# A change to a kernel

A Trainium2 kernel in raw Bass. Each change is traced through the code before it is run; then its result is given, and at the end why.

## The inputs

From the reference program:

~~~python
kernel_name = 'mk_decoder_preln_d2_seqx_r8_d6f03a'
~~~

The reference program's inputs, by name, type and shape:

~~~text
x: float32 [32, 56, 128]
ctx_1024: float32 [32, 1500, 128]
L0_attn_Wq: float32 [128, 128]
L0_attn_Wk: float32 [128, 128]
L0_attn_Wv: float32 [128, 128]
L0_attn_rel_table: float32 [255, 16]
L0_attn_gamma: float32 [128]
L0_attn_beta: float32 [128]
L0_xattn_Wq: float32 [128, 1024]
L0_xattn_bq: float32 [1024]
L0_xattn_Wk: float32 [128, 1024]
L0_xattn_bk: float32 [1024]
L0_xattn_Wv: float32 [128, 1024]
L0_xattn_bv: float32 [1024]
L0_xattn_Wo: float32 [1024, 128]
L0_xattn_bo: float32 [128]
L0_ffn_Wg: float32 [128, 8]
L0_ffn_W1: float32 [8, 128, 512]
L0_ffn_b1: float32 [8, 512]
L0_ffn_W2: float32 [8, 512, 128]
L0_ffn_b2: float32 [8, 128]
L1_attn_k1: float32 [16, 128]
L1_attn_k2: float32 [16, 128]
L1_attn_k3: float32 [16, 128]
L1_attn_a1: float32 [16, 64, 1]
L1_attn_a2: float32 [16, 64, 1]
L1_attn_b1: float32 [16, 64, 1]
L1_attn_b2: float32 [16, 64, 1]
L1_attn_c: float32 [16, 64, 1]
L1_attn_value_weight: float32 [16, 128, 64]
L1_attn_output_weight: float32 [16, 128, 64]
L1_xattn_Wq: float32 [128, 128]
L1_xattn_Wk: float32 [128, 128]
L1_xattn_Wv: float32 [128, 128]
L1_xattn_Wo: float32 [128, 128]
L1_ffn_shared_gate: float32 [256, 128]
L1_ffn_shared_up: float32 [256, 128]
L1_ffn_shared_down: float32 [128, 256]
L1_ffn_gate_w: float32 [8, 128, 256]
L1_ffn_up_w: float32 [8, 128, 256]
L1_ffn_down_w: float32 [8, 256, 128]
L1_ffn_router_w: float32 [8, 128]
L1_ffn_routing_bias: float32 [8]
~~~

## The kernel

This version passes the check below. Parts that the changes do not touch are left out, as marked.

~~~python
import numpy as np
import concourse.bass as bass
from contextlib import ExitStack
from concourse import mybir
ALU = mybir.AluOpType
ACT = mybir.ActivationFunctionType
F32 = mybir.dt.float32
BF16 = mybir.dt.bfloat16
F16 = mybir.dt.float16
I32 = mybir.dt.int32
U32 = mybir.dt.uint32
AX = mybir.AxisListType.X
B, S, D, H = 32, 56, 128, 16
NT = 16
# ... lines 15 to 29 left out
    def wait_ge(self, sem, n):
        if self.had.get(id(sem), 0) < n:
            self.had[id(sem)] = n
            self.e.wait_ge(sem, n)
class Signal:
    def __init__(self, sem, base, step):
        self.sem, self.base, self.step = sem, base, step
# ... lines 37 to 44 left out
def decoder(nc, a, out):
    with ExitStack() as ctx:
# ... lines 47 to 49 left out
        def signal(name, total, step=1, over=None):
            name = over or name
            if name not in sems:
                sems[name] = [ctx.enter_context(nc.semaphore(name)), 0]
            s = Signal(sems[name][0], sems[name][1], step)
            sems[name][1] += total * step
            return s
        ps = ctx.enter_context(nc.psum_tensor("ps", [128, 8, 512], F32))
        XR = sb("XR", [128, NT, D])
        ident = sb("ident", [128, 128])
# ... lines 60 to 71 left out
        def mem(n, dt=F32):
            w = n if dt == F32 else (n + 1) // 2
            place["used"] += w
            assert place["used"] <= ARENA_WORDS, place["used"]
            o = place["used"] - w if place["low"] else ARENA_WORDS - place["used"]
            v = ARENA[:, o:o + w]
            return v if dt == F32 else v.bitcast(dt)
# ... lines 79 to 113 left out
        def ln_turn(e, w, k, t, bk, free):
# ... lines 115 to 118 left out
            e.transpose(ps[:, bk, 0:128], ln_row(k, t)[0], ident[:, :]).then_inc(ln(TURN, k, t)[0], 1)
            free[bk] = ln(OUT, k, t)
        def ln_copy(e, w, k, t, bk):
            w.wait_ge(*ln(TURN, k, t))
            e.copy(XT[k % 2][:, 128 * t:128 * t + 128], ps[:, bk, 0:128]).then_inc(ln(OUT, k, t)[0], 1)
# ... lines 124 to 129 left out
        def final_pe(e, w, k, t, free, banks=(7, 7)):
# ... lines 131 to 139 left out
        free = [None] * 8
        tabled, p2_exp = signal("tabled", 1), signal("p2_exp", 1)
        def first_sp(e, w):
            xv = a["x"].rearrange("(t h) s d -> h s t d", h=2)
            for n in range(4):
                sl = slice(4 * n, 4 * n + 4)
# ... lines 146 to 148 left out
                if n == 0:
                    e.dma_start(ident[:, :], a["c_ident"]).then_inc(id_in.sem, 16)
# ... lines 151 to 154 left out
        def l0_attn():
# ... lines 156 to 179 left out
            doubled, v_mm, v_cp = signal("doubled", 8), signal("v_mm", 8), signal("v_cp", 8)
# ... lines 181 to 193 left out
            def load(e, w):
                for n, dst in (("Wq", wq), ("Wk", wk), ("Wv", wv)):
                    e.dma_start(dst, a["L0_attn_" + n]).then_inc(w_in.sem, 16)
                for n, dst in (("gamma", gam), ("beta", bet)):
                    e.dma_start(dst, a["L0_attn_" + n].rearrange("(o d) -> o d", o=1).broadcast_to([128, 128])) \
# ... lines 199 to 202 left out
                for ap, f, lo, hi in rel_parts:
                    src = bass.AP(rt.tensor, (6 - ap) * 16 + 56 * (lo - 16 * ap), [[56, hi - lo], [112, 8], [1, 56]])
                    e.dma_start(relb[lo - 56 * f:hi - 56 * f, :, f, :], src).then_inc(rel_in.sem, 16)
            def prep_pool(e, w):
                e.memset(bT[0:112, :, :], 0.0).then_inc(bias_zero.sem, 1)
            def pe(e, w):
                def scores(t):
# ... lines 210 to 214 left out
                    for r in range(2):
                        rows = slice(64 * r, 64 * r + 64)
                        for b in range(2):
                            c = 64 * (2 * t + b)
                            m = e.matmul(ps[64 * b:64 * b + 64, b0 + r, 0:448], qT[rows, c:c + 64],
                                         Km[rows, t % 2, b].rearrange("p h k -> p (h k)"), start=True, stop=True)
                    m.then_inc(scored.sem, 1)
                    free[b0] = free[b0 + 1] = shifted(t + 1)
                def project(n):
                    w.wait_ge(*w_in(3))
                    w.wait_ge(*ln_out(0, 4 * n + 3))
                    sl = slice(512 * n, 512 * n + 512)
# ... lines 227 to 231 left out
                    for v in (2 * n, 2 * n + 1):
# ... lines 233 to 239 left out
                        m.then_inc(v_mm.sem, 1)
                        free[bk] = v_cp(v + 1)
                for n in range(5):
# ... lines 243 to 245 left out
                    if n == 4:
                        w.wait_ge(*rel_in(len(rel_parts)))
                        for half in range(2):
                            bk = 2 + half
                            w.wait_ge(*free[bk])
                            for i in range(4):
                                m = e.transpose(ps[0:112, bk, 56 * i:56 * i + 56],
                                                relb[0:56, 4 * half + i].rearrange("p f k -> p (f k)"), ident[0:56, 0:56])
# ... lines 254 to 258 left out
                for t in range(NT + 5):
                    if t + 1 < NT:
                        scores(t + 1)
                    if t == 1:
                        w.wait_ge(*v_cp(8))
# ... lines 264 to 273 left out
                    if 0 <= u < NT:
                        w.wait_ge(*exped(u + 1))
                        for q in range(2):
                            bk = at["P", u, q]
                            w.wait_ge(*free[bk])
                            for k in range(4):
                                pr = 4 * q + k
                                m = e.transpose(ps[0:112, bk, 128 * k:128 * k + 128],
                                                E[:, u % 3, 2 * pr:2 * pr + 2, :].rearrange("p h k -> p (h k)"), ident[:, :])
# ... lines 283 to 300 left out
            def dve(e, w):
                for n in range(6):
# ... lines 303 to 313 left out
                    if n >= 2:
                        w.wait_ge(*par_in(1))
                        for v in (2 * n - 4, 2 * n - 3):
                            w.wait_ge(*v_mm(v + 1))
                            e.tensor_tensor(Vb[0:112, 4 * v:4 * v + 4, :, 0:16],
                                            ps[0:112, 4 + v % 4, :].rearrange("p (b c n) -> p b c n", b=4, c=8),
                                            pm[0:112].rearrange("p (c n) -> p c n", c=8).unsqueeze(1)
                                            .broadcast_to([112, 4, 8, 16]), ALU.mult).then_inc(v_cp.sem, 1)
# ... lines 322 to 370 left out
            def act(e, w):
                for n in range(5):
# ... lines 373 to 375 left out
                    if n:
                        b0 = 2
                        sl = slice(512 * n - 512, 512 * n)
                        w.wait_ge(*q_mm(n))
                        e.copy(qT[:, sl], ps[:, b0, :]).then_inc(q_cp.sem, 1)
                        w.wait_ge(*k_mm(n))
                        e.copy(kT[:, sl], ps[:, b0 + 1, :]).then_inc(k_cp.sem, 1)
                for t in range(NT + 5):
                    if t == 1:
                        for g in range(4):
                            w.wait_ge(*base_mm(g + 1))
                            e.copy(base[:, :, 2 * g:2 * g + 2, :].rearrange("p t c n -> p c t n"),
                                   ps[:, 4 + g, :].rearrange("p (c t n) -> p c t n", c=2, t=NT)).then_inc(base_cp.sem, 1)
                    u = t - 1
                    if 0 <= u < NT:
                        for q in range(2):
# ... lines 392 to 394 left out
                            e.copy(PT[0:112, u % 2, 4 * q:4 * q + 4, :],
# ... lines 396 to 403 left out
            def pool(e, w):
# ... lines 405 to 412 left out
                for n in range(5):
# ... lines 414 to 416 left out
                    if n:
                        for v in (2 * n - 2, 2 * n - 1):
                            w.wait_ge(*ln_out(0, 2 * v + 1))
                            if v >= 2:
                                w.wait_ge(*v_mm(v - 1))
# ... lines 422 to 450 left out
        def l0_xattn():
# ... lines 452 to 480 left out
            v_mm, v_cp = signal("v_mm", B), signal("v_cp", B)
# ... lines 482 to 486 left out
            def load(e, w):
                for dst, src in loads:
                    e.dma_start(dst, src).then_inc(xw_in.sem, 16)
# ... lines 490 to 492 left out
            def prep_dve(e, w):
# ... lines 494 to 496 left out
                e.tensor_copy(idb, ident[:, :]).then_inc(consts.sem, 1)
                e.tensor_copy(bvr, bv.unsqueeze(2).broadcast_to([128, 8, 128])).then_inc(bv_wide.sem, 1)
            def pe_queries(e, w, j):
                p, hf = divmod(j, 2)
                x = xT[:, 256 * p:256 * p + 256].rearrange("p (b s) -> p b s", s=64)[:, :, 0:56]
                w.wait_ge(*ln_out(1, 2 * p + 1))
                for c in range(4):
                    w.wait_ge(*free[Q_BANK + c // 2])
                    m = e.matmul(ps[:, Q_BANK + c // 2, 224 * (c % 2):224 * (c % 2) + 224],
                                 wq[:, 128 * (4 * hf + c):128 * (4 * hf + c) + 128], x, start=True, stop=True)
                m.then_inc(q_mm.sem, 1)
                free[Q_BANK] = free[Q_BANK + 1] = q_cp(j + 1)
            def pe_keys(e, w, j):
                p, hf = divmod(j, 2)
                for c in range(4):
                    w.wait_ge(*free[K_BANK + c // 2])
                    m = e.matmul(ps[:, K_BANK + c // 2, 224 * (c % 2):224 * (c % 2) + 224],
                                 wk[:, 128 * (4 * hf + c):128 * (4 * hf + c) + 128], ck[:, 4 * p:4 * p + 4, :], start=True, stop=True)
                m.then_inc(k_mm.sem, 1)
                free[K_BANK] = free[K_BANK + 1] = k_cp(j + 1)
            def pe_values(e, w, t):
                wr = wv.rearrange("p (c r d) -> p r c d", c=8, r=2)
                for b in range(2):
# ... lines 520 to 523 left out
                    m.then_inc(v_mm.sem, 1)
                    free[V_BANK + b] = v_cp(2 * t + b + 1)
# ... lines 526 to 538 left out
            def pe(e, w):
                queries, keys, values = (lambda t, f=f: f(e, w, t) for f in (pe_queries, pe_keys, pe_values))
                def scores(t):
# ... lines 542 to 548 left out
                    for c in range(8):
                        i = (pair + c // 4) % 3
                        for b in range(2):
                            n = 56 * (2 * (t % 2) + b)
                            for r in range(2):
                                rows = slice(64 * r, 64 * r + 64)
                                m = e.matmul(ps[64 * b:64 * b + 56, r ^ b, 56 * c:56 * c + 56], qT[rows, i, c % 4, n:n + 56],
                                             kT[rows, i, c % 4, n:n + 56], start=False, stop=True, skip_group_check=True)
                    m.then_inc(scored.sem, 1)
                    free[0] = free[1] = shifted(t + 1)
                def turn(t):
                    w.wait_ge(*divided(t + 1))
                    for g in range(2):
                        w.wait_ge(*free[T_BANK + g])
                        for k in range(4):
                            m = e.transpose(ps[:, T_BANK + g, 128 * k:128 * k + 128],
                                            E[:, t % 3, 4 * g + k].rearrange("p r k -> p (r k)"), ident[:, :])
                        m.then_inc(turned.sem, 1)
                        free[T_BANK + g] = p_cp(2 * t + g + 1)
                def apply(t):
                    w.wait_ge(*v_cp(2 * t + 2))
# ... lines 570 to 610 left out
            def dve_half(e, w, j, dst, bank, bias, mm, cp):
# ... lines 612 to 614 left out
                e.tensor_tensor(dst[:, j % 3].rearrange("p (g c) n -> p g c n", g=2),
# ... lines 616 to 661 left out
            def act_values(e, w, t):
                if t >= 2:
                    w.wait_ge(*applied(t - 1))
                for b in range(2):
                    w.wait_ge(*v_mm(2 * t + b + 1))
                    e.copy(V[0:120, t % 2, b, :], ps[0:120, V_BANK + b, :]).then_inc(v_cp.sem, 1)
            def front_act(e, w):
                act_values(e, w, 0)
                w.wait_ge(*xb_mm(1))
                e.copy(xb, ps[:, 0, 0:128]).then_inc(xb_cp.sem, 1)
            def act(e, w):
                early = stages[2].parts["early_act"]
                for t in range(NT + 1):
                    if 1 <= t <= NT:
                        for g in range(2):
# ... lines 677 to 679 left out
                            e.copy(PT[:, 4 * g:4 * g + 4, :], ps[:, T_BANK + g, :].rearrange("p (k n) -> p k n", k=4)) \
# ... lines 681 to 686 left out
                    if 1 <= t <= NT:
                        for b in range(2):
# ... lines 689 to 691 left out
                            e.copy(CT[:, :, 64 * b:64 * b + 64], ps[:, C_BANK + b, :].rearrange("p (c n) -> p c n", c=8)) \
# ... lines 693 to 698 left out
            def pool(e, w):
# ... lines 700 to 703 left out
                for t in range(NT + 1):
# ... lines 705 to 724 left out
                    if t + 1 < NT:
                        w.wait_ge(*v_mm(2 * t + 4))
# ... lines 727 to 734 left out
        def l0_ffn():
# ... lines 736 to 759 left out
            tri = mem(128)
# ... lines 761 to 782 left out
            loads += [(rec[:, :, 1024:1028], a[p + "b1"].rearrange("e f c -> f e c")),
                      (rec[:, :, 1028:1156], a[p + "b2"].unsqueeze(0).broadcast_to([128, 8, 128])),
                      (rev, a["c_rev"]), (val, a["c_valid"]), (tri, a["c_tristrict"]), (pad[0], a["c_pad0"]), (pad[1], a["c_pad1"]),
# ... lines 786 to 795 left out
            scattered = [signal("scattered%d" % c, 2 * (b - a), 16) for c, (a, b) in enumerate(SPLIT)]
            xs_in = [signal("xs_in%d" % d, 2, 16, over=o) for d, o in enumerate(("rel_in", "xw_in", "id_in"))]
            x_turn, x_cp, w_cp = signal("x_turn", len(groups), over="doubled"), signal("x_cp", len(groups), over="base_cp"), signal("w_cp", NI)
            up_mm, gated, down_mm, y_cp = (signal(n, c) for n, c in (("up_mm", NI), ("gated", 4 * NI), ("down_mm", NI), ("y_cp", NI)))
            y_out = [signal("y_out%d" % r, (NI + 7 - r) // 8, 16, over=o) for r, o in
                     enumerate(("x_in0", "x_in1", "x_in2", "x_in3", "w_in", "gb_in", "head_in", "par_in"))]
# ... lines 802 to 806 left out
            def load(e, w):
                for dst, src in loads:
                    e.dma_start(dst, src).then_inc(f0_in.sem, 16)
# ... lines 810 to 814 left out
            def load_slots(e, w, c):
                w.wait_ge(*scattered[c](2 * (SPLIT[c][1] - SPLIT[c][0])))
                w.wait_ge(*tabled(1))
                for d, (lo, hi) in enumerate(parts_of[c]):
# ... lines 819 to 822 left out
            def early_sp(e, w):
                q = "L1_attn_"
                row = lambda n: a[q + n].rearrange("(o n) -> o n", o=1).broadcast_to([128, 1024])
                for dst, n in ((rowA[:, 0:1024], "a1"), (rowA[:, 1024:], "a2"), (rowB[:, 0:1024], "b1"), (rowB[:, 1024:], "b2"),
                               (rowC, "c")):
                    e.dma_start(dst, row(n)).then_inc(rows_in.sem, 16)
# ... lines 829 to 869 left out
            def turn_slots(e, w, g):
# ... lines 871 to 874 left out
                for i in range(n):
                    m = e.transpose(ps[:, bk, 128 * i:128 * i + 128], XSB[:, k + i], ident[:, :])
# ... lines 877 to 1111 left out
            def early_dve(e, w, t, at):
# ... lines 1113 to 1118 left out
                if t == 1:
                    w.wait_ge(*f0_in(len(loads)))
                    e.tensor_copy(trib, tri).then_inc(tri_cast.sem, 1)
# ... lines 1122 to 1148 left out
            def copy_slots(e, w, g):
# ... lines 1150 to 1155 left out
                e.copy(XST[:, g % 3, 0:128 * n], ps[:, bk, 0:128 * n]).then_inc(x_cp.sem, 1)
            def hide(e, w, i):
                w.wait_ge(*up_mm(i + 1))
                if i >= 2:
                    w.wait_ge(*down_mm(i - 1))
                for c in range(4):
                    e.activation(hT[:, i % 2, c, :], ps[:, i % 2, 128 * c:128 * c + 128], ACT.Gelu,
                                 bias=WT[:, i % NW, 1024 + c:1025 + c], scale=1.0).then_inc(gated.sem, 1)
            def gate(e, w, c):
                lo, hi = SPLIT[c]
                w.wait_ge(*sel(NSEL * c + 3))
                e.activation(G[:, lo:hi], G[:, lo:hi], ACT.Exp, bias=0.0, scale=1.0).then_inc(gate_exp.sem, 1)
            def early_act(e, w, t, at):
                if at == "exped" and t == 11:
                    gate(e, w, 0)
                if at == "last" and t == 7:
                    w.wait_ge(*angle(6))
                    e.activation(rowB, rowB, ACT.Sin, bias=0.0, scale=1.0).then_inc(sine.sem, 1)
                if at == "last" and t == 10:
                    w.wait_ge(*angle(8))
                    e.activation(PP[:, 16:32], PP[:, 16:32], ACT.Exp, bias=0.0, scale=1.0).then_inc(p2_exp.sem, 1)
                if at == "last" and t == NT - 1:
                    copy_slots(e, w, 0)
                    copy_slots(e, w, 1)
                    hide(e, w, 0)
                if at == "exped" and t == NT:
                    hide(e, w, 1)
            def act(e, w):
                for i in range(2, NI + 1):
                    if i < NI:
                        hide(e, w, i)
                    for g in turned_at(i):
                        copy_slots(e, w, g)
                    if i == 2:
                        ln_copy(e, w, 2, NT - 1, 5)
                    if i == 4:
                        gate(e, w, 1)
                    if i in norm_at:
                        w.wait_ge(*routed(2))
                        ln_copy(e, w, 3, norm_at[i], 5)
                stages[3].parts["front_act"](e, w)
            def scatter(e, w, c, n):
                lo, hi = SPLIT[c]
                t, k = divmod(n, 2)
                w.wait_ge(*blank_in(4))
                w.wait_ge(*ln(NX, 2, lo + t))
                w.wait_ge(*sel(NSEL * c + 26))
                e.indirect_dma_start(XS[c], bass.IndirectOffsetOnAxis(IDX[:, lo + t, k:k + 1], 0), XN[:, lo + t, :], None) \
                    .then_inc(scattered[c].sem, 16)
            def gather(e, w, t):
                c, j = divmod(t, 8)
                w.wait_ge(*blank_in(4))
                w.wait_ge(*routed(2))
                for mark in chunk_out(c):
                    w.wait_ge(*mark)
                if c:
                    w.wait_ge(*combined(t - 8))
                for k in range(2):
                    e.indirect_dma_start(xT[:, 256 * j + 128 * k:256 * j + 128 * k + 128], None, YS[c],
                                         bass.IndirectOffsetOnAxis(IDX[:, t, k:k + 1], 0)).then_inc(gathered[j].sem, 16)
            def early_pool(e, w, t, place):
                n = 5 * (t - 12) + place
                if t >= 12 and n < 16:
                    scatter(e, w, 0, n)
            def pool(e, w):
                for n in range(16):
                    scatter(e, w, 1, n)
                for j in range(10):
                    if j >= 2:
                        ln_power(e, w, 3, j - 2)
                    if j < 8:
                        gather(e, w, j)
            return Stage(load=load, prep_pool=prep_pool, early_sp=early_sp, early_pe=early_pe, early_dve=early_dve, early_act=early_act,
                         early_pool=early_pool, sp=sp, pe=pe, dve=dve, act=act, pool=pool, gather=gather, combine=combine,
                         combined=combined, late=lambda: [g(4) for g in gathered], words=place["used"],
                         end=lambda: [y_cp(NI), down_mm(NI), gated(4 * NI), kept(11), w_cp(NI)] + chunk_out(1))
        def l1_attn():
            vw = mem(1024)
            ow = mem(1024).rearrange("p (c n) -> p c n", c=8)
            k3 = mem(48)
            tri = mem(128)
            P1, P2 = PP[:, 0:16], PP[:, 16:32]
# ... lines 1238 to 1247 stand in the diff
                     (tri, a["c_tri"])]
            a1_in = signal("a1_in", len(loads), 16)
# ... lines 1250 to 1255 stand in the diff
            h16 = lambda v: v.rearrange("p (h k) -> p h k", h=16)
            wide = lambda v: v.unsqueeze(2).broadcast_to([128, 16, 64])
            def load(e, w):
                for dst, src in loads:
                    e.dma_start(dst, src).then_inc(a1_in.sem, 16)
            Z_BANK, X_BANK = 2, 7
            F_AT = ((3, 0), (2, 128))
            def factors(e, w, t):
                g, i = divmod(t, 8)
                bk, o = F_AT[g]
                w.wait_ge(*ln_out(3, t))
                if i == 0 and free[bk]:
                    w.wait_ge(*free[bk])
                m = e.matmul(ps[:, bk, o + 48 * i:o + 48 * i + 48], xT[:, 128 * t:128 * t + 128], k3, start=True, stop=True)
                if i == 7:
                    m.then_inc(z_mm.sem, 1)
                    free[bk] = z_step(3 * g + 2)
            def project(e, w, t):
                lhs = xT[:, 128 * t:128 * t + 128]
                w.wait_ge(*ln_out(3, t))
                for bk in range(2):
                    if free[bk]:
# ... lines 1278 to 1284 stand in the diff
                zg = z[:, 8 * g:8 * g + 8]
                w.wait_ge(*tabled(1))
                w.wait_ge(*z_mm(g + 1))
                e.tensor_tensor(zg[:, :, 0:16], zs[:, :, 0:16], P1.unsqueeze(1).broadcast_to([128, 8, 16]), ALU.add) \
                    .then_inc(z_step.sem, 1)
                e.tensor_scalar(zg[:, :, 16:48], zs[:, :, 16:48], 20.0, -20.0, ALU.min, ALU.max).then_inc(z_step.sem, 1)
                w.wait_ge(*z_step(3 * g + 1))
                e.tensor_scalar(zg[:, :, 0:16], zg[:, :, 0:16], 20.0, -20.0, ALU.min, ALU.max).then_inc(z_step.sem, 1)
            def exponent(e, w, g):
                w.wait_ge(*z_step(3 * g + 3))
                e.activation(z[:, 8 * g:8 * g + 8], z[:, 8 * g:8 * g + 8], ACT.Exp, bias=0.0, scale=1.0).then_inc(z_exp.sem, 1)
            def values_out(e, w, t):
                if t >= 2:
# ... lines 1298 to 1304 stand in the diff
                diag, more = zg[:, :, 16:32], zg[:, :, 32:48]
                s = 6 * g
                w.wait_ge(*z_exp(g + 1))
                w.wait_ge(*p2_exp(1))
                e.tensor_tensor(more, more, P2.unsqueeze(1).broadcast_to([128, 8, 16]), ALU.mult).then_inc(d_step.sem, 1)
                w.wait_ge(*d_step(s + 1))
                w.wait_ge(*runz_mm(g + 1))
                e.tensor_tensor(dg, ps[:, Z_BANK, 0:128].rearrange("p (t n) -> p t n", t=8), more, ALU.mult) \
                    .then_inc(d_step.sem, 1)
                w.wait_ge(*d_step(s + 2))
                e.tensor_tensor(dg, dg, diag, ALU.add).then_inc(d_step.sem, 1)
                w.wait_ge(*d_step(s + 3))
                e.reciprocal(dg, dg).then_inc(d_step.sem, 1)
                w.wait_ge(*d_step(s + 4))
                e.tensor_tensor(diag, diag, dg, ALU.mult).then_inc(d_step.sem, 1)
                e.tensor_tensor(more, more, dg, ALU.mult).then_inc(d_step.sem, 1)
            def front_pe(e, w):
                w.wait_ge(*a1_in(len(loads)))
                for t in range(8):
                    factors(e, w, t)
# ... lines 1325 to 1330 stand in the diff
            def pe(e, w):
                def run_factors(g):
                    w.wait_ge(*free[Z_BANK])
                    w.wait_ge(*z_exp(g + 1))
                    e.matmul(ps[:, Z_BANK, 0:128], tri, z[:, 8 * g:8 * g + 8, 0:16], start=True, stop=True) \
                        .then_inc(runz_mm.sem, 1)
                    free[Z_BANK] = d_step(6 * g + 2)
                def running(t):
# ... lines 1339 to 1355 stand in the diff
                    w.wait_ge(*free[X_BANK])
                    for c in range(8):
                        w.wait_ge(*o_cp(2 * t + c // 4 + 1))
                        m = e.matmul(ps[:, X_BANK, 0:128], OT[:, t % 2, c, :], ow[:, c, :], start=(c == 0), stop=(c == 7))
                    m.then_inc(projected.sem, 1)
                    free[X_BANK] = joined(t + 1)
                run_factors(0)
                for t in range(1, NT + 4):
                    if t < NT:
                        project(e, w, t)
                    if t <= NT:
                        running(t - 1)
                    if t == 7:
                        run_factors(1)
                    for u in LATE_NORM.get(t - 2, ()):
                        ln_turn(e, w, 3, u, Z_BANK, free)
                    stages[4].parts["early_pe"](e, w, t)
                    if t >= 4:
                        ln_turn(e, w, 4, t - 4, X_BANK, free)
                    if 2 <= t <= NT + 1:
                        turn(t - 2)
                    if 3 <= t <= NT + 2:
                        output(t - 3)
                    if t == 6:
                        for i in range(8, NT):
                            factors(e, w, i)
            LATE_GATHER = {0: (8, 9, 10), 1: (11, 12), 2: (13, 14), 3: (15,)}
            LATE_NORM = {1: (8, 9), 2: (10, 11), 3: (12, 13), 4: (14, 15)}
            def dve(e, w):
                for t in range(NT + 4):
                    if t >= 4:
                        ln_scale(e, w, 4, t - 4)
                    if t < NT:
                        if t >= 2:
# ... lines 1390 to 1396 stand in the diff
                    if 0 <= u < NT:
# ... lines 1398 to 1406 stand in the diff
                    u = t - 3
                    if 0 <= u < NT:
                        w.wait_ge(*projected(u + 1))
                        e.tensor_tensor(XR[:, u, :], ps[:, X_BANK, 0:128], XR[:, u, :], ALU.add).then_inc(joined.sem, 1)
                        w.wait_ge(*joined(u + 1))
                        ln_stats(e, w, 4, u)
                    for u in LATE_NORM.get(t - 1, ()):
                        ln_scale(e, w, 3, u)
                    for u in LATE_NORM.get(t, ()):
                        stages[2].parts["combine"](e, w, u)
                        ln_stats(e, w, 3, u)
                    stages[4].parts["early_dve"](e, w, t)
                    if t == 6:
                        clip(e, w, 1)
                    if t == 7:
                        denominators(e, w, 1)
            def act(e, w):
# ... lines 1424 to 1429 stand in the diff
                        ln_copy(e, w, 3, u, Z_BANK)
                    stages[4].parts["early_act"](e, w, t, ("keys", "values"))
                    if t >= 4:
                        w.wait_ge(*stages[2].parts["combined"](8 + (t - 4) // 2))
                        ln_copy(e, w, 4, t - 4, X_BANK)
                    u = t - 2
                    if 0 <= u < NT:
                        if u >= 2:
                            w.wait_ge(*projected(u - 1))
                        for hf in range(2):
                            w.wait_ge(*turned(2 * u + hf + 1))
                            e.copy(OT[:, u % 2, 4 * hf:4 * hf + 4, :], ps[:, 5 + hf, :].rearrange("p (c n) -> p c n", c=4)) \
                                .then_inc(o_cp.sem, 1)
                    stages[4].parts["early_act"](e, w, t, ("high",))
            def pool(e, w):
                between = stages[4].parts["between"]
                for mark in stages[2].parts["end"]():
                    w.wait_ge(*mark)
                for t in range(NT + 3):
                    late = LATE_GATHER.get(t, ())
                    for u in late[:2] if t == 0 else ():
                        stages[2].parts["gather"](e, w, u)
                    for u in LATE_NORM.get(t - 1, ()):
                        ln_power(e, w, 3, u)
# ... lines 1454 to 1464 stand in the diff
                    if t >= 3:
                        ln_power(e, w, 4, t - 3)
                        between.append(ln(INV, 4, t - 3))
                    if t < 4:
                        stages[4].parts["chore_pool"](e, w, t)
                    stages[4].parts["early_pool"](e, w, t, ("sine", "low"))
            def sp(e, w):
                stages[4].parts["early_sp"](e, w)
            return Stage(load=load, words=place["used"], front_pe=front_pe, front_dve=front_dve, front_act=front_act, sp=sp, pe=pe, dve=dve, act=act, pool=pool,
                         end=lambda: ln_done(4))
        def l1_xattn():
            hm, wo = mem(2), mem(128)
            cq, sq = mem(64), mem(64)
            keys = place["used"]
            slots = lambda n: mem(n * 4 * SK, BF16).rearrange("p (i g k) -> p i g k", i=n, g=4)
            values_of = lambda n: mem(n * NK * 136).rearrange("p (i t g n) -> p i t g n", i=n, t=NK, g=8)
            KSa, Va = slots(3), values_of(2)
            spare = place["used"]
            T0, T1 = (mem(n * 500).rearrange("p (i k) -> p i k", i=n) for n in (2, 3))
            T2 = mem(500)
            Kh, Kl = mem(SK, BF16), mem(SK, BF16)
            Q = XT[1]
            QS = mem(4 * TP, BF16).rearrange("p (g n) -> p g n", g=4)
            Qt = mem(512)
            Qh, Ql = mem(TP, BF16), mem(TP, BF16)
            spare = spare, place["used"]
            passing = stages[2].parts["words"] - SK
            assert place["used"] <= passing
            place["used"] = passing
            C = [mem(SK) for _ in range(3)]
            C = [C[1], C[2], C[0]]
            wq, wqr, wk, wv = (mem(128) for _ in range(4))
            cos, sin = mem(SK), mem(SK)
            tables_end = place["used"]
            assert place["used"] <= ARENA_WORDS - stages[3].parts["words"]
            KSb, Vb = slots(1), values_of(1)
            KS = [KSa[:, 0], KSa[:, 1], KSa[:, 2], KSb[:, 0]]
            V = [Va[:, 0], Va[:, 1], Vb[:, 0]]
            Q0 = mem(3 * 448, BF16).rearrange("p (i g j s) -> p i g j s", i=3, g=4, j=2)
            Q1 = mem(2 * 448, BF16).rearrange("p (i n) -> p i n", i=2)
            NP_ = 4
            Pb = mem(NP_ * 896).rearrange("p (i n) -> p i n", i=NP_)
            mxp = mem(2 * 8 * 3).rearrange("p (i e c) -> p i e c", i=2, e=8)
            mx8 = mem(8)
            MS = mem(4 * 128, BF16).rearrange("p (g n) -> p g n", g=4)
            identb = mem(112, BF16)
            Om = mem(224)
            R = mem(16).rearrange("p (u j c) -> p u j c", u=2, j=2)
            Y = mem(128)
            YT = mem(2 * 128).rearrange("p (i n) -> p i n", i=2)
            xT = XT[0]
            p = "L1_xattn_"
            tables = [(wk, a[p + "WkT"]), (wv, a[p + "WvT"]), (wq, a[p + "WqT"]), (wqr, a[p + "WqRT"])]
            tables += [(v[:, 500 * ch:500 * ch + 500], a[n][:, 500 * ch:500 * ch + 500])
                       for ch in range(3) for v, n in ((cos, "c_cos"), (sin, "c_sin"))]
            loads = [(wo, a[p + "WoT"]), (hm, a["c_own"]), (cq, a["c_cosq"]), (sq, a["c_sinq"])]
            ones = lambda dst, r: (dst[r:r + 16].rearrange("p i g k -> p (i g k)"), a["c_ones"][:, 0:dst.shape[1] * 4 * SK])
            loads += [x for r in (48, 112) for x in (ones(KSa, r), (QS[r:r + 16].rearrange("p g n -> p (g n)"), a["c_zero"]))]
            c0_in, c1_in, c2_in = signal("c0_in", len(tables), 16), signal("c1_in", len(loads), 16), signal("c2_in", 2, 16)
            qs_in = [signal("qs_in%d" % i, 6, 16) for i in range(2)]
            ctx_in = [signal("ctx_in%d" % i, 3 * ((B + 2 - i) // 3), 16) for i in range(3)]
            ks_in = [signal("ks_in%d" % i, 6 * (B // 4), 16) for i in range(4)]
            ctx_of = lambda b: ctx_in[b % 3](3 * (b // 3) + 3)
            ks_of = lambda b: ks_in[b % 4](6 * (b // 4) + 6)
            kd_in = [signal("kd_in%d" % i, B, 16) for i in range(2)]
            kd_of = lambda b: kd_in[b % 2](2 * (b // 2) + 2)
            qd_in = signal("qd_in", 4, 16)
            KD = nc.dram_tensor("key_parts", [2, 2, 128, SK], BF16, kind="Internal").ap()
            QD = nc.dram_tensor("query_parts", [2, 128, TP], BF16, kind="Internal").ap()
            blank, v_one = signal("blank", 4), signal("v_one", 6)
            q_mm, q_step, q_split = signal("q_mm", 4), signal("q_step", 12), signal("q_split", 8)
            k_mm = signal("k_mm", 3 * B)
            k_cp, k_cos, k_sum, k_hi, k_lo = (signal("k_" + n, 3 * B) for n in ("cp", "cos", "sum", "hi", "lo"))
            k_sin = signal("k_sin", 6 * B)
            masked = signal("masked", B)
            v_mm, v_cp = signal("xv_mm", 3 * B), signal("xv_cp", 3 * B)
            peak_mm, peaked = signal("peak_mm", 12 * B), signal("peaked", 12 * B)
            shift_step, shift_t, q_full = signal("shift_step", 3 * B), signal("shift_t", B), signal("q_full", B)
            scored, exped = signal("scored", 2 * NK * B), signal("exped", 2 * NK * B)
            applied, owned = signal("applied", NK * B), signal("owned", B)
            o_mm, o_rc, o_div, o_t, o_cp = (signal("o_" + n, B) for n in ("mm", "rc", "div", "t", "cp"))
            projected, joined = signal("projected", NT), signal("joined", NT)
            def side(b):
# ... lines 1548 to 1610 left out
                if b == B - 4:
                    f[0].append(("exp", 0))
                    f[1].append(("choose", "chances"))
                    for i, part in enumerate(("first", "earliest", "others", "second", "next", "picks")):
# ... lines 1615 to 1713 left out
            def fetch(e, b, ch):
                sl = slice(500 * ch, 500 * ch + 500)
                e.dma_start(C[b % 3][:, sl], a["ctxT"][b][:, sl]).then_inc(ctx_in[b % 3].sem, 16)
            def load(e, w):
# ... lines 1718 to 1721 left out
                for dst, src in loads:
                    e.dma_start(dst, src).then_inc(c1_in.sem, 16)
# ... lines 1724 to 1728 left out
            def stack(e, dst, parts, i, landed):
                u, k = divmod(i, 3)
                r = 64 * u + 16 * k
                e.dma_start(dst[r:r + 16], parts[k].rearrange("(i u g) n -> u i g n", u=2, g=4)[u]).then_inc(landed.sem, 16)
            def write_query(e, w, part):
                sl = slice(512 * part, 512 + 1536 * part)
                for k, src in enumerate((Qh, Ql)):
                    w.wait_ge(*q_split(6 * part + k + 1))
                    e.dma_start(QD[k][:, sl], src[:, sl]).then_inc(qd_in.sem, 16)
            def stack_query(e, w, part):
                sl = slice(512 * part, 512 + 1536 * part)
# ... lines 1740 to 1748 left out
            def sp_step(e, w, step):
# ... lines 1750 to 1770 left out
                elif kind == "fetch":
                    w.wait_ge(*k_mm(3 * b - 6))
                    w.wait_ge(*v_mm(3 * b - 6))
                    fetch(e, b, step[2])
                elif kind == "weights":
                    w.wait_ge(*q_step(12))
                    w.wait_ge(*k_mm(3 * B))
                    w.wait_ge(*v_mm(3 * B))
# ... lines 1779 to 1790 left out
            def sp(e, w):
                for r in (48, 112):
                    dst, src = ones(KSb, r)
                    e.dma_start(dst, src).then_inc(c2_in.sem, 16)
# ... lines 1795 to 1802 left out
            def pe_step(e, w, step):
                kind, b = step[:2]
                b1 = at.get(step)
                if kind == "query":
                    n = step[1]
                    sl = slice(512 * n, 512 * n + 512)
# ... lines 1809 to 1821 left out
                elif kind == "values":
# ... lines 1823 to 1829 left out
                    m.then_inc(v_mm.sem, 1)
                    free[b1] = v_cp(3 * b + q + 1)
                elif kind == "peak":
# ... lines 1833 to 1839 left out
                    for h in range(2):
                        r = slice(64 * h, 64 * h + 64)
# ... lines 1842 to 1853 left out
                elif kind == "score":
# ... lines 1855 to 1862 left out
                    for g in range(4):
                        for h in range(2):
                            r = slice(64 * h, 64 * h + 64)
# ... lines 1866 to 1870 left out
                elif kind == "apply":
# ... lines 1872 to 1875 left out
                    w.wait_ge(*v_cp(3 * b + kt // 4 + 1))
# ... lines 1877 to 1886 left out
                elif kind == "fold":
                    w.wait_ge(*owned(b + 1))
                    w.wait_ge(*free[b1])
                    for i in range(4):
                        m = e.transpose(ps[0:56, b1, 128 * i:128 * i + 128], Om[:, 56 * i:56 * i + 56], ident[:, :])
                    m.then_inc(o_mm.sem, 1)
                    free[b1] = o_div(b + 1)
                elif kind == "turn":
                    w.wait_ge(*free[b1])
                    w.wait_ge(*o_div(b + 1))
                    e.transpose(ps[:, b1, 0:56], Y[0:56, :], ident[0:56, 0:56]).then_inc(o_t.sem, 1)
# ... lines 1898 to 1916 left out
            def dve_step(e, w, step):
                kind, b = step[:2]
                b1 = at.get(step)
                if kind == "query":
                    n = step[1]
                    sl = slice(512 * n, 512 * n + 512)
# ... lines 1923 to 1936 left out
                elif kind == "clear":
# ... lines 1938 to 1940 left out
                    e.tensor_copy(identb, ident[:, 0:112]).then_inc(blank.sem, 1)
# ... lines 1942 to 2000 left out
            def act_step(e, w, step):
                kind, b = step[:2]
                b1 = at.get(step)
                if kind == "keys":
# ... lines 2005 to 2009 left out
                    e.copy(T0[:, n % 2, :], ps[:, b1, 0:500]).then_inc(k_cp.sem, 1)
                elif kind == "high":
# ... lines 2012 to 2015 left out
                    e.copy(Kh[:, 500 * ch:500 * ch + 500], T1[:, (3 * b + ch) % 3, :]).then_inc(k_hi.sem, 1)
                elif kind == "values":
# ... lines 2018 to 2021 left out
                    w.wait_ge(*v_mm(3 * b + q + 1))
                    e.copy(V[b % 3][:, 4 * q:4 * q + 4, :, 0:16],
                           ps[:, b1, :].rearrange("p (k g n) -> p k g n", k=4, g=8)).then_inc(v_cp.sem, 1)
# ... lines 2025 to 2033 left out
                elif kind == "halve":
# ... lines 2035 to 2037 left out
                    e.copy(MS[0:112].rearrange("p g (t r) -> p g t r", t=2)[:, :, :, 48],
                           mx8[0:112, :].rearrange("p (g t) -> p g t", g=4)).then_inc(shift_step.sem, 1)
                elif kind == "own":
# ... lines 2041 to 2043 left out
                    e.copy(Om, ps[:, 3, 0:224]).then_inc(owned.sem, 1)
                elif kind == "turn":
# ... lines 2046 to 2049 left out
                    e.copy(YT[:, t % 2, 64 * (b % 2):64 * (b % 2) + 56], ps[:, b1, 0:56]).then_inc(o_cp.sem, 1)
# ... lines 2051 to 2063 left out
            def pool_step(e, w, step):
                kind, b = step[:2]
                if kind in ("blend", "sine"):
                    ch = step[2]
                    n = 3 * b + ch
                    sl = slice(500 * ch, 500 * ch + 500)
# ... lines 2070 to 2084 left out
                elif kind == "low":
                    ch = step[2]
                    sl = slice(500 * ch, 500 * ch + 500)
# ... lines 2088 to 2123 left out
        def l1_ffn():
# ... lines 2125 to 2133 left out
            tri = mem(128)
# ... lines 2135 to 2173 left out
            consts = [(wr, a[p + "router_wT"]),
                      (rb, a[p + "routing_bias"].rearrange("(o n) -> o n", o=1).broadcast_to([128, 8])),
                      (rev, a["c_rev"]), (val, a["c_valid"]), (tri, a["c_tristrict"]), (pad, a["c_pad2"]),
# ... lines 2177 to 2189 left out
            xs_in = [signal("xs_in%d" % d, 1, 16, over=o) for d, o in enumerate(("rel_in", "xw_in", "id_in"))]
# ... lines 2191 to 2193 left out
            y_out = [signal("y_out%d" % r, (N1 + 7 - r) // 8, 16, over=o) for r, o in
                     enumerate(("x_in0", "x_in1", "x_in2", "x_in3", "w_in", "gb_in", "head_in", "par_in"))]
# ... lines 2196 to 2214 left out
            def load_consts(e, w):
                for dst, src in consts:
                    e.dma_start(dst, src).then_inc(consts_in.sem, 16)
                e.dma_start(XS, a["c_blank"][0:128 * N1 + LAST_PADS]).then_inc(blank_in.sem, 16)
                e.dma_start(YS[128 * N1:], a["c_blank"][0:LAST_PADS]).then_inc(blank_in.sem, 16)
            def load_weights(e, w):
                for dst, src in loads:
                    e.dma_start(dst, src).then_inc(weights_in.sem, 16)
            def load_slots(e, w):
                w.wait_ge(*scattered(2 * T))
                for d, (k, n) in enumerate(parts_of):
# ... lines 2226 to 2266 left out
            def turn_slots(e, w, g):
# ... lines 2268 to 2271 left out
                for i in range(n):
                    m = e.transpose(ps[:, bk, 128 * i:128 * i + 128], XSB[:, k + i], ident[:, :])
# ... lines 2274 to 2359 left out
            def copy_counts(e, w, bk):
                w.wait_ge(*counted(1))
                e.copy(CNT, ps[:, bk, 0:16 * T + 16].rearrange("p (t n) -> p t n", n=16)).then_inc(pick.sem, 1)
# ... lines 2363 to 2425 left out
            def halve(e, w, n, src, m4, m2, dst, op):
                w.wait_ge(*pick(n))
                e.tensor_tensor(m4, src[:, :, 0:4], src[:, :, 4:8], op).then_inc(pick.sem, 1)
# ... lines 2429 to 2431 left out
                e.tensor_tensor(dst, m2[:, :, 0], m2[:, :, 1], op).then_inc(pick.sem, 1)
# ... lines 2433 to 2515 left out
            def step_dve(e, w, step, bk):
                if step[0] == "cast":
                    w.wait_ge(*consts_in(len(consts)))
                    e.tensor_copy(trib, tri).then_inc(tri_cast.sem, 1)
# ... lines 2520 to 2582 left out
            def copy_slots(e, w, g):
# ... lines 2584 to 2588 left out
                e.copy(XST[:, g % 3, 0:128 * n], ps[:, turn_bank(g), 0:128 * n]).then_inc(x_cp.sem, 1)
# ... lines 2590 to 2594 left out
            def result(e, w, i):
# ... lines 2596 to 2598 left out
                e.copy(Y[:, i % 8], ps[:, 6 + i % 2, 0:128]).then_inc(y_cp.sem, 1)
# ... lines 2600 to 2674 left out
        for k, f in enumerate((l0_attn, l0_xattn, l0_ffn, l1_attn, l1_xattn, l1_ffn)):
            place.update(used=0, low=k % 2 == 0 or k == 5)
            stages.append(f())
        def program(engine, e, w):
            for k, s in enumerate(stages):
# ... lines 2680 to 2713 left out
def constants():
# ... lines 2715 to 2741 left out
    for i, (n, (lo, hi)) in enumerate(zip(SLOTS, SPLIT)):
# ... lines 2743 to 2800 left out
~~~

## The check

Each version is built for the chip and then run in the instruction-level simulator with its race detector on. The run must end, and the outputs must be finite and agree with the reference within bounds. A version can fail by a data race, a semaphore race, a deadlock, NaN or inf, wrong values, a read of memory that it has not written, or a refusal by the build. The simulator fills memory that was never written with NaN and refuses most reads of bytes that still belong to an earlier tile.

## Change 1, to the kernel above

~~~diff
--- before.py
+++ after.py
@@ -1238,10 +1238,11 @@
             spare = mem(4 * 1024).rearrange("p (i n) -> p i n", i=4)
             z = mem(NT * 48).rearrange("p (t n) -> p t n", t=NT)
             U, O = spare[:, 0:2], spare[:, 2:4]
-            Vs = mem(2 * 1024).rearrange("p (i n) -> p i n", i=2)
+            Vs = mem(5 * 512).rearrange("p (s n) -> p s n", s=5)
             O2 = mem(1024)
             den = mem(256).rearrange("p (t n) -> p t n", t=NT)
             OT = mem(2 * 1024).rearrange("p (i c n) -> p i c n", i=2, c=8)
+            swap = mem(128)
             xT = XT[1]
             p = "L1_attn_"
             loads = [(vw, a[p + "value_weight"]), (ow, a[p + "output_weight"]), (k3, a[p + "k123"]),
@@ -1250,6 +1251,8 @@
             z_mm, v_mm, z_step, z_exp, v_cp, u_mul = (signal(n, c) for n, c in (("z_mm", 2), ("v_mm", 16), ("z_step", 6),
                                                                              ("z_exp", 2), ("v_cp", 16), ("u_mul", 16)))
             runz_mm = signal("runz_mm", 2)
+            swap_set, crossed = signal("swap_set", 2), signal("crossed", 12)
+            v_other = signal("v_other", 16)
             run_mm, d_step, o_mul, o2_mul, o_add = (signal(n, c) for n, c in (("run_mm", 16), ("d_step", 12), ("o_mul", 16),
                                                                          ("o2_mul", 16), ("o_add", 16)))
             turned, o_cp, projected, joined = signal("turned", 32), signal("o_cp", 32), signal("projected", 16), signal("joined", 16)
@@ -1278,7 +1281,7 @@
                         w.wait_ge(*free[bk])
                     m = e.matmul(ps[:, bk, :], lhs, vw[:, 512 * bk:512 * bk + 512], start=True, stop=True)
                 m.then_inc(v_mm.sem, 1)
-                free[0] = free[1] = v_cp(t + 1)
+                free[0], free[1] = v_cp(t + 1), v_other(t + 1)
             def clip(e, w, g):
                 bk, o = F_AT[g]
                 zs = ps[:, bk, o:o + 384].rearrange("p (t k) -> p t k", t=8)
@@ -1298,7 +1301,12 @@
                     w.wait_ge(*u_mul(t - 1))
                     w.wait_ge(*o2_mul(t - 1))
                 w.wait_ge(*v_mm(t + 1))
-                e.copy(Vs[:, t % 2].rearrange("p (b n) -> p b n", b=2), ps[:, 0:2, :]).then_inc(v_cp.sem, 1)
+                e.copy(Vs[:, t % 2:t % 2 + 4:3], ps[:, 0:2, :]).then_inc(v_cp.sem, 1)
+                if t:
+                    w.wait_ge(*o2_mul(t))
+                for r in range(2):
+                    m = e.copy(Vs[64 * r:64 * r + 64, 2], ps[64 - 64 * r:128 - 64 * r, 1, :])
+                m.then_inc(v_other.sem, 1)
             def denominators(e, w, g):
                 zg = z[:, 8 * g:8 * g + 8]
                 dg = den[:, 8 * g:8 * g + 8]
@@ -1325,6 +1333,18 @@
                 project(e, w, 0)
             def front_dve(e, w):
                 clip(e, w, 0)
+                for hf in range(2):
+                    e.tensor_copy(swap[:, 64 * hf:64 * hf + 64], ident[:, 64 - 64 * hf:128 - 64 * hf]).then_inc(swap_set.sem, 1)
+            def cross(e, w, g):
+                ts = slice(8 * g, 8 * g + 8)
+                diag, more, dg = z[:, ts, 16:32], z[:, ts, 32:48], den[:, ts]
+                w.wait_ge(*d_step(6 * g + 6))
+                for i, (dst, src) in enumerate(((dg, diag), (diag, more))):
+                    if i:
+                        w.wait_ge(*crossed(6 * g + 3))
+                    e.copy(dst[:, :, 0:8], src[:, :, 0:8]).then_inc(crossed.sem, 1)
+                    for r in range(2):
+                        e.copy(dst[64 * r:64 * r + 64, :, 8:16], src[64 - 64 * r:128 - 64 * r, :, 8:16]).then_inc(crossed.sem, 1)
             def front_act(e, w):
                 exponent(e, w, 0)
                 values_out(e, w, 0)
@@ -1339,17 +1359,22 @@
                     w.wait_ge(*u_mul(t + 1))
                     for hf in range(2):
                         w.wait_ge(*free[3 + hf])
-                        m = e.matmul(ps[:, 3 + hf, :], tri, U[:, t % 2, 512 * hf:512 * hf + 512], start=True, stop=True)
+                        for r in range(2):
+                            rows, o = slice(64 * r, 64 * r + 64), 64 * (r ^ hf)
+                            m = e.matmul(ps[o:o + 64, 3 + hf, :], tri[rows, rows], U[rows, t % 2, 512 * hf:512 * hf + 512],
+                                         start=True, stop=True)
                     m.then_inc(run_mm.sem, 1)
                     free[3] = free[4] = o_mul(t + 1)
                 def turn(t):
                     w.wait_ge(*o_add(t + 1))
+                    w.wait_ge(*swap_set(2))
                     for hf in range(2):
                         if free[5 + hf]:
                             w.wait_ge(*free[5 + hf])
                         for c in range(4):
                             k = 4 * hf + c
-                            m = e.transpose(ps[:, 5 + hf, 128 * c:128 * c + 128], O[:, t % 2, 128 * k:128 * k + 128], ident[:, :])
+                            m = e.transpose(ps[:, 5 + hf, 128 * c:128 * c + 128], O[:, t % 2, 128 * k:128 * k + 128],
+                                            swap if hf else ident[:, :])
                         m.then_inc(turned.sem, 1)
                         free[5 + hf] = o_cp(2 * t + hf + 1)
                 def output(t):
@@ -1390,7 +1415,8 @@
                             w.wait_ge(*run_mm(t - 1))
                         w.wait_ge(*v_cp(t + 1))
                         w.wait_ge(*z_exp(t // 8 + 1))
-                        e.tensor_tensor(h16(U[:, t % 2]), h16(Vs[:, t % 2]), wide(z[:, t, 0:16]), ALU.mult).then_inc(u_mul.sem, 1)
+                        e.tensor_tensor(U[:, t % 2].rearrange("p (s h k) -> p s h k", s=2, h=8), Vs[:, t % 2:t % 2 + 4:3].rearrange("p s (h k) -> p s h k", h=8),
+                                        z[:, t, 0:16].rearrange("p (s h) -> p s h", s=2).unsqueeze(3).broadcast_to([128, 2, 8, 64]), ALU.mult).then_inc(u_mul.sem, 1)
                     if t == 0:
                         denominators(e, w, 0)
                     u = t - 1
@@ -1398,9 +1424,9 @@
                         if u >= 2:
                             w.wait_ge(*turned(2 * u - 2))
                         w.wait_ge(*run_mm(u + 1))
-                        w.wait_ge(*d_step(6 * (u // 8) + 6))
+                        w.wait_ge(*crossed(6 * (u // 8) + 6))
                         e.tensor_tensor(h16(O[:, u % 2]), ps[:, 3:5, :].rearrange("p b (h k) -> p (b h) k", h=8),
-                                        wide(z[:, u, 32:48]), ALU.mult).then_inc(o_mul.sem, 1)
+                                        wide(z[:, u, 16:32]), ALU.mult).then_inc(o_mul.sem, 1)
                         w.wait_ge(*o_mul(u + 1))
                         w.wait_ge(*o2_mul(u + 1))
                         e.tensor_tensor(O[:, u % 2], O[:, u % 2], O2, ALU.add).then_inc(o_add.sem, 1)
@@ -1424,6 +1450,8 @@
                 for t in range(1, NT + 4):
                     if t < NT:
                         values_out(e, w, t)
+                    if t in (1, 8):
+                        cross(e, w, t // 8)
                     if t == 7:
                         exponent(e, w, 1)
                     for u in LATE_NORM.get(t - 2, ()):
@@ -1454,11 +1482,12 @@
                         between.append(ln(INV, 3, u))
                     stages[4].parts["early_pool"](e, w, t, ("total",))
                     if t < NT:
-                        w.wait_ge(*v_cp(t + 1))
-                        w.wait_ge(*d_step(6 * (t // 8) + 6))
+                        w.wait_ge(*v_other(t + 1))
+                        w.wait_ge(*crossed(6 * (t // 8) + 3))
                         if t:
                             w.wait_ge(*o_add(t))
-                        e.tensor_tensor(h16(O2), h16(Vs[:, t % 2]), wide(z[:, t, 16:32]), ALU.mult).then_inc(o2_mul.sem, 1)
+                        e.tensor_tensor(O2.rearrange("p (s h k) -> p s h k", s=2, h=8), Vs[:, t % 2:3:2 - t % 2].rearrange("p s (h k) -> p s h k", h=8),
+                                        den[:, t].rearrange("p (s h) -> p s h", s=2).unsqueeze(3).broadcast_to([128, 2, 8, 64]), ALU.mult).then_inc(o2_mul.sem, 1)
                         between.append(o2_mul(t + 1))
                     for u in late[2:] if t == 0 else late:
                         stages[2].parts["gather"](e, w, u)
~~~

### Trace

1. The diff hunk by hunk.
- Buffers: `Vs` goes from 2×1024 words (2048) to 5 slots of 512 (2560). `swap = mem(128)` is new. Growth is 640 words, 2560 bytes a partition.
- Signals: `swap_set` (2), `crossed` (12), `v_other` (16).
- `project`: bank 0 is freed by `v_cp`, bank 1 by `v_other`.
- `values_out` (ACT): copies banks 0 and 1 into slots t%2 and t%2+3, waits `o2_mul(t)` when t>0, then copies bank 1 with its partition halves exchanged into slot 2.
- `front_dve`: builds `swap`. New `cross` (ACT) writes `den` and `z[..16:32]`.
- `running` (PE): two 64-row matmuls per bank into banks 3 and 4. `turn` uses `swap` for hf=1.
- DVE: the U product uses the new slots; the O product reads `z[:, u, 16:32]` after `crossed`.
- `act`: calls `cross` at t=1 and t=8.
- Pool: the O2 product waits `v_other(t+1)` and `crossed(6*(t//8)+3)`, and reads `Vs` and `den`.

2. Slots. `Vs[:, t % 2:t % 2 + 4:3]` gives 0,3 for even t and 1,4 for odd t, all under 5. `Vs[:, t % 2:3:2 - t % 2]` gives 0,2 for even t and 1,2 for odd t. The first-half value and the exchanged second half are therefore paired correctly. Products have shape [128, 2, 8, 64] on both sides, with the scalar broadcast from `p (s h)`.

3. Is the exchange consistent? For hf=1, `o = 64 * (r ^ hf)`: rows 0-63 of U land in partitions 64-127 of bank 4, and rows 64-127 in 0-63. O therefore holds heads 8 to 15 with halves exchanged. `cross` puts `diag` into `den` and then `more` into `diag`, both with heads 8:16 exchanged. `swap[:, 0:64]` is `ident[:, 64:128]` and the reverse, so `in.T @ swap` brings the columns back. This needs `tri` to have no terms between the two 64-row blocks; the constant's lines are left out, so this point stays open.

4. Do the split matmuls collide in a bank? Bank 3 gets r=0 at partitions 0-63 and r=1 at 64-127; bank 4 gets the opposite halves. The Trainium skill's PSUM page quotes the vendor that different row tiles may not access the same bank at the same time, while its measured collision is per bank and 32-partition quadrant. Here the quadrants are disjoint. Each `start=True` clears bits only in the quadrants it writes, so neither result disturbs the other. The vendor's wording is stricter than that measurement, so a small risk remains here.

5. Order inside `cross`. The first three copies read `diag` and write `den`; then `crossed(6 * g + 3)` is waited before `diag` is overwritten. Each copy counts one, three per pass and six per group, 12 in total, which agrees with the signal. `d_step(6 * g + 6)` covers the final two products of `denominators`, the last readers of `dg` there. Pool waits for 3 (den ready) and DVE for 6 (z ready). The counts agree.

6. Reuse of slot 2. It is written at each t and read by Pool at each t, so it has a single buffer. The guard is `if t: w.wait_ge(*o2_mul(t))`, meaning that Pool's product for t-1 has completed. That closes overwriting. Slots t%2 and t%2+3 are guarded by `u_mul(t - 1)` and `o2_mul(t - 1)` from t=2, which cover the readers of t-2.

7. Only the second of the two slot-2 copies increments `v_other`. Does that cover the first? The Trainium skill's PSUM page calls ScalarE's queue strict FIFO, but states in-order completion outright only for MATMULs. The question stays open and counts as possible, not certain.

8. The new wait of step 6 creates a dependence of ACT on Pool. Can it be met on the first trip? ACT begins with `front_act`: `exponent(e, w, 0)` and `values_out(e, w, 0)`. For t=0 the guard is skipped, so `v_cp` reaches 1 and `v_other` reaches 1. `front_act` ends there; the next line of the file is `def pe`.

9. ACT's main loop starts at t=1: `values_out(e, w, 1)` comes first, and only then `if t in (1, 8): cross(e, w, t // 8)`. Inside `values_out(1)` the t>=2 block is skipped, `v_mm(2)` is waited, the copy raises `v_cp` to 2, and then ACT waits for `o2_mul(1)`.

10. Who raises `o2_mul` to 1? Only Pool, in its trip t=0, by the O2 product. Before it Pool runs `w.wait_ge(*v_other(1))`, which is met, and `w.wait_ge(*crossed(6 * (t // 8) + 3))`, which is `crossed(3)`. Only the copies in `cross` raise `crossed`, and its only call is in ACT's loop, group 0 at t=1, after `values_out(e, w, 1)`.

11. The cycle: ACT holds at `o2_mul(1)`; Pool holds at `crossed(3)`; the copies that would raise `crossed` stand behind ACT's hold on ACT's in-order queue. Could the wait be dropped by the cache in `wait_ge`? It emits when `self.had` is below n, and this is ACT's first wait on that semaphore at that level, since `o2_mul(t - 1)` starts at t=2. Could a different increment satisfy it? `crossed` is a new name, and `o2_mul` counts one per Pool trip. Neither escape exists.

12. Does the second group show the same cycle? `values_out(8)` waits `o2_mul(8)`, Pool's t=7 product, whose own wait on `crossed` is for `crossed(3)`, in group 0. `cross(1)` then follows at t=8, before Pool's t=8 product needs `crossed(9)`. Only the first group locks.

13. Remaining engines. DVE's O product for u=0 waits `crossed(6)`, so DVE stops as well. PE stops at `turn(0)`, which waits `o_add(1)`. `project(2)` needs `v_other(2)` on bank 1, which is never reached.

14. Weighing. The partial increment of `v_other` is possible at most, the row-tile placement has disjoint quadrants, and the growth in words is small. The cycle ACT `o2_mul(1)` → Pool `crossed(3)` → ACT `cross(0)` occurs on every schedule and needs no unseen line. The forecast is that the run stops in stage `l1_attn` before the first O2 product, as a deadlock.

Verdict before the run: it deadlocks (chance of passing: 2 in 100).

### Result

The version deadlocked.

~~~text
DeadlockException: Deadlock detected!
simulate(): machine quiescent with 19 timeline(s) still parked — deadlock:
  core 0 I-16807: parked on SemWait { wait: SyncWait { sync_type: semaphore, id: 194, ant_name: Some("crossed"), wait_mode: sem_ge_imm, wait_value: Some(6), wait_reg: None }, receive_overhead_ns: 7 }
  core 0 I-20404: parked on SemWait { wait: SyncWait { sync_type: semaphore, id: 199, ant_name: Some("o2_mul"), wait_mode: sem_ge_imm, wait_value: Some(1), wait_reg: None }, receive_overhead_ns: 8 }
  core 0 I-24508: parked on SemWait { wait: SyncWait { sync_type: semaphore, id: 194, ant_name: Some("crossed"), wait_mode: sem_ge_imm, wait_value: Some(3), wait_reg: None }, receive_overhead_ns: 35 }
[cut]
~~~

## Trying a fix

Step 11 found this cycle. The printed part of the cut message shows `o2_mul` at 1 (ACT), `crossed` at 3 (Pool) and `crossed` at 6 (DVE). `cross(e, w, 0)` must be issued before the hold in `values_out(e, w, 1)`; swapping the two calls keeps slot 2's guard.

~~~diff
--- before.py
+++ after.py
@@ -1449,8 +1449,8 @@
             def act(e, w):
                 for t in range(1, NT + 4):
+                    if t in (1, 8):
+                        cross(e, w, t // 8)
                     if t < NT:
                         values_out(e, w, t)
-                    if t in (1, 8):
-                        cross(e, w, t // 8)
                     if t == 7:
                         exponent(e, w, 1)
~~~

`cross` for group 0 needs only `d_step(6)`, from DVE's trip 0, whose inputs `v_cp(1)`, `z_exp(1)` and `runz_mm(1)` precede ACT's trip 1. For group 1, `d_step(12)` comes from DVE's trip 7, which needs no printed result of `values_out(8)`. Counts and space stay unchanged. The open risks are the single increment of `v_other` over two copies, the block structure of `tri` and the unseen early steps of stage 4; a pass is likelier than not. Chance of passing: 77 in 100.

The patched version passed the check.

The run confirms that issuing `cross` before the hold ends the deadlock; the patched version was not run on a chip. The patch cures the fault and keeps the whole change. The copies that raise `v_cp(2)` and `v_cp(9)` now stand behind `cross`. Step 12 shows no cycle at t = 8, so that swap was not needed. "`d_step(6)`" is not all that `cross` waits for: `crossed(3)` follows, raised by its own copies. Of the inputs named for it, `runz_mm(1)` comes from PE and is not ordered before ScalarE's trip 1; what counts is that its printed waits need nothing from that trip. `denominators` also waits for `p2_exp(1)`, which stage 2's `early_act` raises.

## Why change 1 failed

The rule comes from the code, with each engine running its own stream in order: a wait must not stand ahead of the instructions that its own fulfilment needs. Before the change, `values_out` first waited for Pool's `o2_mul` at t = 2, and the two waits in front of Pool's first O2 product were for `v_cp(1)` and `d_step(6)`, neither of which needs a printed instruction of ScalarE's loop. A chip would hang too: the Trainium skill's page on hangs names an unsatisfiable set of semaphore waits as a usual cause (not run).

The trace in hindsight. The forecast of a deadlock was right. Steps 9 to 11 decided it.

Step 13 is false in "PE stops at `turn(0)`, which waits `o_add(1)`". At t = 2 `project(e, w, t)` comes before `turn(t - 2)`; its bank 1 then waits for `v_other(2)`, so PE is held in `project(2)` at the latest and does not reach `turn(0)`. The same step's last sentence gives that wait.

Step 3 rested on a left-out constant for `tri`. The patched version keeps those lines, and its outputs agree with the reference, which bears out the split of `tri`. It also keeps the one increment for two copies of step 7 and the row tiles of step 4; both pass in the simulator and stay open for the chip.

To carry over. When a change adds a wait on another engine, list what that engine waits for before the awaited increment, through further engines too. Check that whatever of this the waiting engine must itself issue stands earlier in its own stream, above all on the first trip.
